# A change to a kernel

A Trainium2 kernel in raw Bass. Each change is traced through the code before it is run; then its result is given, and at the end why.

## The inputs

From the reference program:

~~~python
kernel_name = 'mk_seq_preln_d1_jaxref_r2_c3e78d'
~~~

The reference program's inputs, by name, type and shape:

~~~text
L0_attn_x: float32 [2, 8192, 512]
L0_attn_Wq: float32 [512, 512]
L0_attn_bq: float32 [512]
L0_attn_Wk: float32 [512, 512]
L0_attn_bk: float32 [512]
L0_attn_Wv: float32 [512, 512]
L0_attn_bv: float32 [512]
L0_attn_Wg1: float32 [512, 16]
L0_attn_bg1: float32 [16]
L0_attn_Wg2: float32 [16, 512]
L0_attn_bg2: float32 [512]
L0_ffn_router_w: float32 [64, 512]
L0_ffn_w_gate: float32 [64, 512, 384]
L0_ffn_w_up: float32 [64, 512, 384]
L0_ffn_w_down: float32 [64, 384, 512]
L0_ffn_ws_gate_up: float32 [512, 768]
L0_ffn_ws_down: float32 [384, 512]
~~~

## The kernel

This version passes the check below. Parts that the changes do not touch are left out, as marked.

~~~python
import math
from contextlib import ExitStack
import concourse.bass as bass
from concourse import mybir
ACT = mybir.ActivationFunctionType
ALU = mybir.AluOpType
AX = mybir.AxisListType
f32, f32r, bf16, i32 = mybir.dt.float32, mybir.dt.float32r, mybir.dt.bfloat16, mybir.dt.int32
P = 128
DIM = 512
KC = DIM // P
H, D = 16, 32
C = 64
HC = C // 2
# ... lines 15 to 20 left out
NCH = TB // C
NBLK = NTOK // TB
E, TOPK, CAP = 64, 8, 256
F = 384
# ... lines 25 to 29 left out
SCALE = 1.0 / math.sqrt(D)
# ... lines 31 to 33 left out
WPART = KC * F
WCOLS = 3 * WPART
PIECES = ([slice(i * WPART // 2, (i + 1) * WPART // 2) for i in range(4)]
          + [slice(2 * WPART + i * DIM, 2 * WPART + (i + 1) * DIM) for i in range(FC)])
# ... lines 38 to 44 left out
        self.sem, self.n, self.early = sem, n, early
# ... lines 46 to 49 left out
        self.pair, self.odd = pair, odd
    def value(self, event, k=None, back=0):
        k = event.n - 1 if k is None else k
        return self.pair * (2 * event.n) + event.after(self.odd - back, k)
# ... lines 54 to 58 left out
def layer_kernel(nc, x, Wq, bq, Wk, bk, Wv, bv, Wg1, bg1, Wg2, bg2, router_w, w_gate, w_up, w_down,
# ... lines 60 to 66 left out
    with nc.allow_non_contiguous_dma(reason="small weights and per-row pieces"):
# ... lines 68 to 72 left out
def phase_tokens(nc, x_rows, Wq, bq, Wk, bk, Wv, bv, Wg1, bg1, Wg2, bg2, router_w, ws_gate_up,
                 ws_down, out_rows, norm_rows, table_dram):
    ctx = ExitStack()
    with ctx:
        def sb(name, shape, dt=f32):
            return ctx.enter_context(nc.sbuf_tensor(name, shape, dt))
        def sem(name):
            return ctx.enter_context(nc.semaphore(name))
        ident = sb("ident", [P, P])
        causal = sb("causal", [P, C])
        decay_mask = sb("decay_mask", [P, P])
        seg_start = sb("seg_start", [P, TB])
        before = sb("before", [P, P], bf16)
# ... lines 86 to 124 left out
        S = sb("S", [P, KC, D])
        U = sb("U", [P, KC, D])
        R = sb("R", [P, NCH, KC, D])
        MX = [sb(f"MX{i}", [P, 8]) for i in range(2)]
        PR = [sb(f"PR{i}", [P, 8, C]) for i in range(2)]
        SU = [sb(f"SU{i}", [P, 8]) for i in range(2)]
        RU = [sb(f"RU{i}", [P, 8]) for i in range(2)]
        AM = [sb(f"AM{i}", [P, 4, P]) for i in range(2)]
        WT = [sb(f"WT{i}", [P, 4, P]) for i in range(2)]
# ... lines 134 to 138 left out
        rs2 = sb("rs2", [P, NT])
        XR = sb("XR", [P, NT, ROW])
        LT = sb("LT", [E, TB])
        LG = sb("LG", [P, NT, E])
        rmx = sb("rmx", [P, NT])
        PB = sb("PB", [P, NT, E])
        rsu = sb("rsu", [P, NT])
        rre = sb("rre", [P, NT])
        top = sb("top", [P, NT, 8])
        RP = sb("RP", [P, NT, E])
        M = sb("M", [P, NT, E], bf16)
        PW = sb("PW", [P, NT, E])
        PO = sb("PO", [P, NT, E])
        VA = sb("VA", [P, NT, E])
        T1 = sb("T1", [P, NT, E])
        T2 = sb("T2", [P, NT, E])
        carry = sb("carry", [P, E])
        key8 = sb("key8", [P, NT, 8])
        slot8 = sb("slot8", [P, NT, 8], i32)
        tokf = sb("tokf", [P, NT])
        toki = sb("toki", [P, NT], i32)
        TG = sb("TG", [P, TB])
        WG = sb("WG", [P, TB])
        HT = [sb(f"HT{i}", [P, FC, TB], f32r) for i in "hl"]
        bank = [ctx.enter_context(nc.psum_tensor(f"bank{i}", [P, 512], f32)) for i in range(GB)]
        sa = ctx.enter_context(nc.psum_tensor("sa", [P, 2, 512], f32))
        pt_bank = ctx.enter_context(nc.psum_tensor("pt_bank", [P, 512], f32))
        ot_bank = ctx.enter_context(nc.psum_tensor("ot_bank", [P, 512], f32))
        begun = sem("begun")
        consts_made = sem("consts_made")
        consts_done = sem("consts_done")
        gate_clear = sem("gate_clear")
        weights_in = sem("weights_in")
        table_clear = sem("table_clear")
        rw_turned = sem("rw_turned")
        rw_ready = sem("rw_ready")
        w_high = sem("w_high")
        w_low = sem("w_low")
        pool_chain = sem("pool_chain")
        pe_apart, dve_apart, pool_apart = (sem(f"{e}_apart") for e in ("pe", "dve", "pool"))
        primed = []
        def event(name, n=1):
            primed.append(Event(sem(name), n, n))
            return primed[-1]
        x_loaded = event("x_loaded", 16)
        rows_stored = event("rows_stored", 16)
        out_stored = event("out_stored", 16)
        scattered = Event(sem("scattered"), 16 * TOPK * NT, 0)
        slots_used = event("slots_used")
        var1_ready = event("var1_ready")
        rstd1_ready = event("rstd1_ready")
        shift1_ready = event("shift1_ready")
        xn_ready = event("xn_ready")
        xt_filled = event("xt_filled", 2)
        xh_ready = event("xh_ready", 2)
        xl_ready = event("xl_ready", 2)
        g1_filled = event("g1_filled")
        g1_tanh = event("g1_tanh", 2)
        s1_ready = event("s1_ready")
        g2_filled = event("g2_filled", 2)
        th_ready = event("th_ready", 4)
        al_ready = event("al_ready")
        q_filled = event("q_filled", 2)
        q_ready = event("q_ready", 4)
        k_filled = event("k_filled", 2)
        k_ready = event("k_ready", 4)
        fs_ready = event("fs_ready")
        inverted = event("inverted")
        qd_half = event("qd_half")
        kd_half = event("kd_half")
        qd_ready = event("qd_ready")
        kd_ready = event("kd_ready")
        v_filled = event("v_filled", 2)
        v_ready = event("v_ready", 2)
        ktok_filled = event("ktok_filled", 2)
        ktok_ready = event("ktok_ready", 2)
# ... lines 215 to 221 stand in the diff
        exped = event("exped", 4)
        p_ready = event("p_ready", 4)
        pt_filled = event("pt_filled", 4)
        w_ready = event("w_ready", 4)
        o_first = event("o_first", 4)
        ot_filled = event("ot_filled", 4)
        ot_evac = event("ot_evac", 4)
        at_filled = event("at_filled", 2)
        x2_ready = event("x2_ready", 2)
        var2_ready = event("var2_ready", 2)
        rstd2_ready = event("rstd2_ready", 2)
        x2n_ready = event("x2n_ready", 2)
        x2t_filled = event("x2t_filled", 2)
        x2h_ready = event("x2h_ready", 2)
        x2l_ready = event("x2l_ready", 2)
        rl_filled = event("rl_filled")
        lt_ready = event("lt_ready")
        rlt_filled = event("rlt_filled")
        logits_shifted = event("logits_shifted")
        router_exped = event("router_exped")
        m_ready = event("m_ready")
        rows_ready = event("rows_ready")
        pos_filled = event("pos_filled")
        pos_used = event("pos_used")
        slots_ready = event("slots_ready")
        gu_filled = event("gu_filled", 3)
        gu_tanh = event("gu_tanh", 3)
        gu_ready = event("gu_ready", 3)
        hh_ready = event("hh_ready", 3)
        hl_ready = event("hl_ready", 3)
        dn_filled = event("dn_filled", 2)
        out_ready = event("out_ready", 2)
        dve_chain = sem("dve_chain")
        READ = {"DK": (dk_used, 0), "G1": (g1_tanh, 1),
                "Qa": (q_ready, 1), "Qb": (q_ready, 3), "G2a": (th_ready, 1), "G2b": (th_ready, 3),
                "Ka": (k_ready, 1), "Kb": (k_ready, 3), "ATr0": (x2_ready, 0), "ATr1": (x2_ready, 1),
                "V0": (v_ready, 0), "V1": (v_ready, 1), "KTok0": (ktok_ready, 0), "KTok1": (ktok_ready, 1),
                "X2Ta": (x2l_ready, 0), "X2Tb": (x2l_ready, 1), "RL": (lt_ready, 0),
                "RLT": (logits_shifted, 0), "GU0": (gu_ready, 0),
                "GU1": (gu_ready, 1), "GU2": (gu_ready, 2), "DN0": (out_ready, 0), "DN1": (out_ready, 1)}
        XT_BANK = (sa[:, 0, :], pt_bank[:, :])
        S_COLS, A_COLS = slice(0, 4 * C), slice(4 * C, 8 * C)
        POS_COLS = slice(2 * P, 2 * P + 3 * E)
        def bank_of(job):
            return bank[BANK_OF[job]]
        def pieces_of(w, chunks, width):
            return [w[:, 0:chunks, i:i + TB] for i in range(0, width, TB)]
        stages = [QT[0], QT[1], KT[0], KT[1], QD, KD, V, X2, KTok, AL, EX]
        staged = []
        for w, src, chunks, width in ((wq, Wq, KC, DIM), (wk, Wk, KC, DIM), (wv, Wv, KC, DIM),
                                      (wsgu, ws_gate_up, KC, 2 * F), (wsd, ws_down, FC, DIM)):
            rows = src.rearrange("(c p) n -> p c n", p=P)
            for i, (high, low) in enumerate(zip(pieces_of(w[0], chunks, width), pieces_of(w[1], chunks, width))):
                st = stages[len(staged)]
                st = (st[:, :, :].rearrange("p a b -> p (a b)")[:, 0:chunks * TB].rearrange("p (c n) -> p c n", c=chunks))
                staged.append((st, high, low, rows[:, :, i * TB:(i + 1) * TB]))
        wg1_f = XR[:, 1, 0:KC * GP].rearrange("p (c n) -> p c n", c=KC)
        rw = XR[0:E, 0, 0:DIM]
        staged.append((wg1_f, wg1[0][:, :, :], wg1[1][:, :, :], None))
        WEIGHT_DMAS = 8
        piece_in = [sem(f"piece_in{i}") for i in range(len(staged) - 1)]
        block = ctx.enter_context(nc.Block())
        @block.sync
        def _(sp):
            def load_x(t):
                sp.dma_start(X[t.buf][:, :, :], x_rows[t.pair * 2 + t.odd, :, :, :]).then_inc(x_loaded.sem, 16)
            sp.wait_ge(begun, 1)
            load_x(Turn(0, 0))
            for (dst, _, _, src), come in zip(staged[:-1], piece_in):
                sp.dma_start(dst, src).then_inc(come, 16)
            sp.wait_ge(gate_clear, 1)
            sp.dma_start(wg1_f[:, :, 0:GH], Wg1.rearrange("(c p) n -> p c n", p=P)).then_inc(weights_in, 16)
            sp.dma_start(wg2[0:GH, :], Wg2).then_inc(weights_in, 16)
            sp.dma_start(rw, router_w).then_inc(weights_in, 16)
            for dst, src in ((bq4, bq), (bk4, bk), (b2, bg2)):
# ... lines 297 to 322 left out
        def _(pool):
# ... lines 324 to 339 left out
            for h in range(2):
                link(nc.gpsimd.affine_select(out=causal[h * C:(h + 1) * C, :], in_=causal[h * C:(h + 1) * C, :],
                                             compare_op=ALU.is_ge, fill=NEG, base=0, pattern=[[-1, C]],
                                             channel_multiplier=1))
            link(nc.gpsimd.memset(decay_mask[:, :], math.sqrt(D)))
            for h in range(2):
                link(nc.gpsimd.affine_select(out=decay_mask[h * C:(h + 1) * C, :],
                                             in_=decay_mask[h * C:(h + 1) * C, :], compare_op=ALU.is_gt,
                                             fill=0.0, base=0, pattern=[[0, 2], [1, C]], channel_multiplier=-1))
# ... lines 349 to 357 left out
            link(nc.gpsimd.memset(seg_start[:, :].rearrange("p (s t) -> p s t", t=HC)[:, :, 0:1], 1.0))
# ... lines 359 to 371 left out
            def decayed_q(t):
# ... lines 373 to 379 left out
                first = QD[:, :, :].rearrange("p c (n s) -> p (c n) s", s=C)[:, :, 0:HC]
                r = AL[:, :, :].rearrange("p c (n s) -> p (c n) s", s=C)[:, :, HC - 1]
                nc.gpsimd.tensor_tensor(first, first, bc(r, HC), ALU.mult).then_inc(qd_ready.sem, 1)
            def decayed_k(t):
                pool.wait_ge(k_ready.sem, t.value(k_ready))
                pool.wait_ge(inverted.sem, t.value(inverted))
                pool.wait_ge(scored.sem, t.value(scored, back=1))
# ... lines 387 to 391 left out
                first = KD[:, :, :].rearrange("p c (n s) -> p (c n) s", s=C)[:, :, 0:HC]
                m = FS[t.buf][:, :, :, 0].rearrange("p c n -> p (c n)")
                nc.gpsimd.tensor_tensor(first, first, bc(m, HC), ALU.mult).then_inc(kd_ready.sem, 1)
# ... lines 395 to 420 left out
        def _(act):
# ... lines 422 to 454 left out
            def ktok_evac(t, k):
                act.wait_ge(ktok_filled.sem, t.value(ktok_filled, k))
                act.wait_ge(dk_filled.sem, t.value(dk_filled, back=1))
                nc.scalar.activation(KTok[:, k, :], bank_of(f"KTok{k}")[:, :], ACT.Copy,
                                     scale=math.sqrt(D)).then_inc(ktok_ready.sem, 1)
# ... lines 460 to 565 left out
        def _(pe):
            seen = []
            def take(job, t, jobs):
                at = jobs.index(job)
                mine = BANK_OF[job]
                prior = [j for j in jobs[:at] if BANK_OF[j] == mine]
# ... lines 572 to 579 left out
                owner = t if (name not in PROJECT or jobs is PROJECT) else t.next()
                pe.wait_ge(ev.sem, owner.value(ev, k, back=back))
                return bank_of(job)
            def split_product(out, stationary, moving, first=True, last=True):
                (sh, sl), (mh, ml) = stationary, moving
                nc.tensor.matmul(out, sh, mh, start=first, stop=False)
                nc.tensor.matmul(out, sh, ml, start=False, stop=False)
                return nc.tensor.matmul(out, sl, mh, start=False, stop=last)
            def both(pair, *at):
                return [p[at] for p in pair]
            ALL = slice(None)
            def xt(t, k):
                b = XT_BANK[k]
                pe.wait_ge(xn_ready.sem, t.value(xn_ready))
                for a in range(2):
                    for tile in range(NT):
                        last = nc.tensor.transpose(b[:, a * TB + tile * P:a * TB + (tile + 1) * P],
                                                   XN[:, tile, (2 * k + a) * P:(2 * k + a + 1) * P], ident[:, :])
                last.then_inc(xt_filled.sem, 1)
            def gate1(t, jobs=JOBS):
                b = take("G1", t, jobs)
                o = t if jobs is PROJECT else t.next()
                pe.wait_ge(xl_ready.sem, o.value(xl_ready))
                for c in range(KC):
                    last = split_product(b[0:GP, 0:TB], both(wg1, ALL, c, ALL), both(XT, ALL, c, ALL), c == 0, c == KC - 1)
                last.then_inc(g1_filled.sem, 1)
            def gate2(t, k, jobs=JOBS):
                b = take("G2a" if k == 0 else "G2b", t, jobs)
                o = t if jobs is PROJECT else t.next()
                pe.wait_ge(s1_ready.sem, o.value(s1_ready))
                for a in range(2):
                    m = 2 * k + a
                    last = nc.tensor.matmul(b[:, a * TB:(a + 1) * TB], wg2[:, m * P:(m + 1) * P], s1[:, :], start=True, stop=True)
                last.then_inc(g2_filled.sem, 1)
            def project(t, k, w, filled, names, jobs=JOBS, parts=(0, 1)):
                b = take(names[k], t, jobs) if 0 in parts else bank_of(names[k])
                for a in parts:
                    m = 2 * k + a
                    for c in range(KC):
                        last = split_product(b[:, a * TB:(a + 1) * TB], both(w, ALL, c, slice(m * P, (m + 1) * P)),
                                             both(XT, ALL, c, ALL), c == 0, c == KC - 1)
                if 1 in parts:
                    last.then_inc(filled.sem, 1)
            def values(t, tile, jobs=JOBS, chunks=range(KC)):
                b = take(f"V{tile}", t, jobs) if 0 in chunks else bank_of(f"V{tile}")
                for c in chunks:
                    last = split_product(b[:, :], both(XT, ALL, c, slice(tile * P, (tile + 1) * P)), both(wv, ALL, c, ALL),
                                         c == 0, c == KC - 1)
                if KC - 1 in chunks:
                    last.then_inc(v_filled.sem, 1)
            def ktok(t, tile, jobs=JOBS):
                b = take(f"KTok{tile}", t, jobs)
                o = t if jobs is PROJECT else t.next()
                pe.wait_ge(kd_ready.sem, o.value(kd_ready))
                for g in range(KC):
                    last = nc.tensor.transpose(b[:, g * P:(g + 1) * P], KD[:, g, tile * P:(tile + 1) * P], ident[:, :])
                last.then_inc(ktok_filled.sem, 1)
            def state_updates(t, odd, jobs=JOBS):
                o = t if jobs is PROJECT else t.next()
                pe.wait_ge(ktok_ready.sem, o.value(ktok_ready))
                pe.wait_ge(v_ready.sem, o.value(v_ready))
                if odd == 0:
                    b = take("DK", t, jobs)
                else:
                    b = bank_of("DK")
                    pe.wait_ge(dk_filled.sem, o.value(dk_filled, 0))
                apart(pe, pe_apart)
                rows = slice(C * odd, C * odd + C)
                for c in range(odd, NCH, 2):
                    for h in range(H):
                        g, r = divmod(h, 4)
                        col = (c * KC + g) * D
                        last = nc.tensor.matmul(b[D * r:D * r + D, col:col + D],
                                                KTok[rows, c // 2, h * D:(h + 1) * D],
                                                V[rows, c // 2, h * D:(h + 1) * D], start=True, stop=True)
                last.then_inc(dk_filled.sem, 1)
# ... lines 656 to 695 stand in the diff
                if u == 0:
                    pe.wait_ge(xl_ready.sem, t.next().value(xl_ready, 1))
                for hp in range(4):
                    last = nc.tensor.transpose(pt_bank[:, hp * P:(hp + 1) * P],
                                               PR[u % 2][:, 2 * hp:2 * hp + 2, :].rearrange("p a b -> p (a b)"), ident[:, :])
                last.then_inc(pt_filled.sem, 1)
            def outputs(t, u):
                tile, half = divmod(u, 2)
                pe.wait_ge(w_ready.sem, t.value(w_ready, u))
                if u % 2 == 0:
                    pe.wait_ge(r_ready.sem, t.value(r_ready, 2 * tile + 1))
                pe.wait_ge(ot_evac.sem, t.value(ot_evac, u - 1))
                if u == 0:
                    pe.wait_ge(pos_used.sem, t.value(pos_used, back=1))
                apart(pe, pe_apart)
                def intra(cc):
# ... lines 712 to 721 stand in the diff
                for cc in range(2):
                    c = 2 * tile + cc
                    for gl in range(2):
                        g = 2 * half + gl
                        col = gl * P + C * cc
                        for r in range(4):
                            nc.tensor.matmul(ot_bank[D * r:D * r + D, col:col + C], R[D * r:D * r + D, c, g, :],
                                             QD[D * r:D * r + D, g, c * C:(c + 1) * C],
                                             start=False, stop=(cc == 0), skip_group_check=True)
                pe.wait_ge(o_first.sem, t.value(o_first, u))
                apart(pe, pe_apart)
                intra(1).then_inc(ot_filled.sem, 1)
            def turn_out(t, tile):
                b = take(f"ATr{tile}", t, JOBS)
                pe.wait_ge(ot_evac.sem, t.value(ot_evac, 2 * tile + 1))
                for g in range(KC):
                    last = nc.tensor.transpose(b[:, g * P:(g + 1) * P], OTs[tile][:, g, :], ident[:, :])
                last.then_inc(at_filled.sem, 1)
            def x2t(t, tile):
                pe.wait_ge(x2n_ready.sem, t.value(x2n_ready, tile))
                for k in range(2):
                    name = "X2Ta" if k == 0 else "X2Tb"
                    b = take(name, t, JOBS) if tile == 0 else bank_of(name)
                    for a in range(2):
                        last = nc.tensor.transpose(b[:, a * TB + tile * P:a * TB + (tile + 1) * P],
                                                   XR[:, tile, (2 * k + a) * P:(2 * k + a + 1) * P], ident[:, :])
                    if tile == NT - 1:
                        last.then_inc(x2t_filled.sem, 1)
            def router(t):
                b = take("RL", t, JOBS)
                for c in range(KC):
                    if c % 2 == 0:
                        pe.wait_ge(x2l_ready.sem, t.value(x2l_ready, c // 2))
                    last = split_product(b[0:E, 0:TB], both(rwT, ALL, c, ALL), both(XT, ALL, c, ALL), c == 0, c == KC - 1)
                last.then_inc(rl_filled.sem, 1)
            def turn_logits(t):
                b = take("RLT", t, JOBS)
                pe.wait_ge(lt_ready.sem, t.value(lt_ready))
                apart(pe, pe_apart)
                for tile in range(NT):
                    last = nc.tensor.transpose(b[:, tile * E:(tile + 1) * E], LT[:, tile * P:(tile + 1) * P], ident[0:E, 0:E])
                last.then_inc(rlt_filled.sem, 1)
            def positions(t):
                b = ot_bank[:, POS_COLS]
                pe.wait_ge(m_ready.sem, t.value(m_ready))
                pe.wait_ge(pos_used.sem, t.value(pos_used, back=1))
                pe.wait_ge(ot_evac.sem, t.value(ot_evac))
                nc.tensor.matmul(b[:, 0:E], before[:, :], M[:, 0, :], start=True, stop=True)
                nc.tensor.matmul(b[:, E:2 * E], ones_b[:, :], M[:, 0, :], start=True, stop=False)
                nc.tensor.matmul(b[:, E:2 * E], before[:, :], M[:, 1, :], start=False, stop=True)
                nc.tensor.matmul(b[:, 2 * E:3 * E], ones_b[:, :], M[:, 0, :], start=True, stop=False)
                nc.tensor.matmul(b[:, 2 * E:3 * E], ones_b[:, :], M[:, 1, :], start=False, stop=True).then_inc(pos_filled.sem, 1)
            def gate_up(t, m):
                b = take(f"GU{m}", t, JOBS)
                for a in range(2):
                    for c in range(KC):
                        last = split_product(b[:, a * TB:(a + 1) * TB],
                                             both(wsgu, ALL, c, slice(a * F + m * P, a * F + (m + 1) * P)),
                                             both(XT, ALL, c, ALL), c == 0, c == KC - 1)
                last.then_inc(gu_filled.sem, 1)
            def down(t, tile, parts=range(FC)):
                b = take(f"DN{tile}", t, JOBS) if 0 in parts else bank_of(f"DN{tile}")
                for m in parts:
                    pe.wait_ge(hl_ready.sem, t.value(hl_ready, m))
                    last = split_product(b[:, :], both(HT, ALL, m, slice(tile * P, (tile + 1) * P)), both(wsd, ALL, m, ALL),
                                         m == 0, m == FC - 1)
                if FC - 1 in parts:
                    last.then_inc(dn_filled.sem, 1)
            pe.wait_ge(consts_made, 1)
            pe.wait_ge(consts_done, 1)
            pe.wait_ge(weights_in, 16 * WEIGHT_DMAS)
            for c in range(KC):
                last = nc.tensor.transpose(bank[0][:, c * E:(c + 1) * E], rw[:, c * P:(c + 1) * P], ident[0:E, 0:E])
            last.then_inc(rw_turned, 1)
            pe.wait_ge(rw_ready, 4)
            pe.wait_ge(w_low, len(staged) + 1)
# ... lines 798 to 869 left out
        def _(dve):
# ... lines 871 to 880 left out
            def mid(ap, n):
                return ap.unsqueeze(1).to_broadcast([ap.shape[0], n, ap.shape[1]])
            def segs(ap):
                return ap.rearrange("p c (s t) -> p (c s) t", t=HC)
            def norm1(t):
                dve.wait_ge(x_loaded.sem, t.value(x_loaded))
                for k in range(NT):
                    ins = v.bn_stats(st1[:, k, :], X[t.buf][:, k, :])
                link(ins)
                apart(dve, dve_apart)
                for k in range(NT):
                    ins = v.bn_aggr(mv1[:, k, :], st1[:, k, :])
                link(ins)
                v.tensor_scalar(ve1[:, :], mv1[:, :, 1], EPS, None, ALU.add).then_inc(var1_ready.sem, 1)
            def shift1(t):
                dve.wait_ge(rstd1_ready.sem, t.value(rstd1_ready))
                dve.wait_ge(xn_ready.sem, t.value(xn_ready, back=1))
                v.scalar_tensor_tensor(sh1[:, :], mv1[:, :, 0], -1.0, rs1[:, :], ALU.mult, ALU.mult).then_inc(shift1_ready.sem, 1)
            def silu1(t):
                dve.wait_ge(g1_tanh.sem, t.value(g1_tanh))
                dve.wait_ge(g2_filled.sem, t.value(g2_filled, back=1))
                v.scalar_tensor_tensor(s1[:, :], t1[:, :], 1.0, z1[:, :], ALU.add, ALU.mult).then_inc(s1_ready.sem, 1)
            def decays(t):
                dve.wait_ge(al_ready.sem, t.value(al_ready))
                dve.wait_ge(qd_ready.sem, t.value(qd_ready, back=1))
                v.memset(segs(EX[:, :, :])[:, :, 0:1], 0.0)
                link(v.tensor_copy(segs(EX[:, :, :])[:, :, 1:HC], segs(AL[:, :, :])[:, :, 0:HC - 1]))
                for m in range(KC):
                    ins = v.tensor_tensor_scan(EX[:, m, :], EX[:, m, :], seg_start[:, :], 0.0, ALU.mult, ALU.add)
                link(ins)
                link(v.tensor_tensor(AL[:, :, :], EX[:, :, :], AL[:, :, :], ALU.mult))
            def products(t):
                v.tensor_copy(FS[t.buf][:, :, :, :].rearrange("p c n a -> p (c n a)"),
                              segs(AL[:, :, :])[:, :, HC - 1]).then_inc(fs_ready.sem, 1)
                dve.wait_ge(fs_ready.sem, t.value(fs_ready))
            def inverse(t, m):
                ins = v.reciprocal(AL[:, m, :], AL[:, m, :])
                if m == KC - 1:
                    ins.then_inc(inverted.sem, 1)
                else:
                    link(ins)
            def values(t, k):
                dve.wait_ge(v_filled.sem, t.value(v_filled, k))
                if k == 0:
                    dve.wait_ge(ot_filled.sem, t.value(ot_filled, back=1))
                    dve.wait_ge(dk_filled.sem, t.value(dk_filled, back=1))
                v.tensor_tensor(V[:, k, :], bank_of(f"V{k}")[:, :], bvb[:, :], ALU.add).then_inc(v_ready.sem, 1)
            def state(t, chunks):
                dve.wait_ge(dk_filled.sem, t.value(dk_filled))
                dve.wait_ge(ot_filled.sem, t.value(ot_filled, back=1))
                for c in chunks:
                    mid_f, end_f = FS[t.buf][:, :, c, 0], FS[t.buf][:, :, c, 1]
                    if c == 0:
                        ins = v.scalar_tensor_tensor(R[:, c, :, :], S[:, :, :], keep[:, bass.ds(t.pair * 2 + t.odd, 1)],
                                                     bc(mid_f, D), ALU.mult, ALU.mult)
                    else:
                        ins = v.tensor_tensor(R[:, c, :, :], S[:, :, :], bc(mid_f, D), ALU.mult)
                    ins.then_inc(r_ready.sem, 1)
                    dve.wait_ge(r_ready.sem, t.value(r_ready, c))
                    dk = bank_of("DK")[:, c * P:(c + 1) * P].rearrange("p (g e) -> p g e", g=KC)
                    ins = v.tensor_tensor(U[:, :, :], R[:, c, :, :], dk, ALU.add)
                    if c == NCH - 1:
                        ins.then_inc(dk_used.sem, 1)
                        dve.wait_ge(dk_used.sem, t.value(dk_used))
                    else:
                        link(ins)
                    link(v.tensor_tensor(S[:, :, :], U[:, :, :], bc(end_f, D), ALU.mult))
            def softmax_a(t, u):
                b = u % 2
                dve.wait_ge(scored.sem, t.value(scored, u))
                if u >= 2:
                    dve.wait_ge(pt_filled.sem, t.value(pt_filled, u - 2))
                else:
                    dve.wait_ge(pt_filled.sem, t.value(pt_filled, back=1))
                mask = causal[:, :].unsqueeze(1).unsqueeze(1).to_broadcast([P, 2, 4, C])
                link(v.tensor_tensor(PR[b][:, :, :].rearrange("p (x n) k -> p x n k", x=2),
# ... lines 957 to 963 stand in the diff
                b = u % 2
                dve.wait_ge(exped.sem, t.value(exped, u))
                link(v.reciprocal(RU[b][:, :], SU[b][:, :]))
                v.tensor_tensor(PR[b][:, :, :], PR[b][:, :, :], bc(RU[b][:, :], C), ALU.mult).then_inc(p_ready.sem, 1)
            def weights(t, u):
                dve.wait_ge(pt_filled.sem, t.value(pt_filled, u))
                dve.wait_ge(a_masked.sem, t.value(a_masked, u))
                if u >= 2:
                    dve.wait_ge(ot_filled.sem, t.value(ot_filled, u - 2))
                else:
                    dve.wait_ge(ot_filled.sem, t.value(ot_filled, back=1))
                v.tensor_tensor(WT[u % 2][:, :, :], pt_bank[:, :].rearrange("p (n k) -> p n k", k=P), AM[u % 2][:, :, :],
                                ALU.add).then_inc(w_ready.sem, 1)
            def residual(t, k):
                dve.wait_ge(at_filled.sem, t.value(at_filled, k))
                if k == 0:
                    dve.wait_ge(out_stored.sem, t.value(out_stored, back=1))
                v.tensor_tensor(X2[:, k, :], bank_of(f"ATr{k}")[:, :], X[t.buf][:, k, :], ALU.add).then_inc(x2_ready.sem, 1)
                dve.wait_ge(x2_ready.sem, t.value(x2_ready, k))
                link(v.bn_stats(st2[:, k, :], X2[:, k, :]))
                apart(dve, dve_apart)
                link(v.bn_aggr(mv2[:, k, :], st2[:, k, :]))
                v.tensor_scalar(ve2[:, k:k + 1], mv2[:, k, 1:2], EPS, None, ALU.add).then_inc(var2_ready.sem, 1)
            def norm2(t, k):
                dve.wait_ge(rstd2_ready.sem, t.value(rstd2_ready, k))
                if k == 0:
                    dve.wait_ge(rows_stored.sem, t.value(rows_stored, back=1))
                    dve.wait_ge(x2t_filled.sem, t.value(x2t_filled, back=1))
                v.tensor_scalar(XR[:, k, 0:DIM], X2[:, k, :], mv2[:, k, 0:1], rs2[:, k:k + 1],
                                ALU.subtract, ALU.mult).then_inc(x2n_ready.sem, 1)
            def route_a(t):
                dve.wait_ge(rlt_filled.sem, t.value(rlt_filled))
                lg = bank_of("RLT")[:, 0:NT * E].rearrange("p (a b) -> p a b", a=NT)
                link(v.tensor_reduce(rmx[:, :], lg, AX.X, ALU.max))
                v.tensor_tensor(LG[:, :, :], lg, bc(rmx[:, :], E), ALU.subtract).then_inc(logits_shifted.sem, 1)
            def route_b(t):
                dve.wait_ge(router_exped.sem, t.value(router_exped))
                link(v.tensor_reduce(rsu[:, :], PB[:, :, :], AX.X, ALU.add))
                link(v.reciprocal(rre[:, :], rsu[:, :]))
                link(v.tensor_tensor(PB[:, :, :], PB[:, :, :], bc(rre[:, :], E), ALU.mult))
                apart(dve, dve_apart)
                for k in range(NT):
                    ins = v.max(top[:, k, :], PB[:, k, :])
                link(ins)
                apart(dve, dve_apart)
                for k in range(NT):
                    ins = v.match_replace(RP[:, k, :], top[:, k, :], PB[:, k, :], -1.0)
                link(ins)
                dve.wait_ge(pos_filled.sem, t.value(pos_filled, back=1))
                v.tensor_tensor(M[:, :, :], RP[:, :, :], PB[:, :, :], ALU.is_lt).then_inc(m_ready.sem, 1)
                dve.wait_ge(m_ready.sem, t.value(m_ready))
                link(v.tensor_tensor(PW[:, :, :], PB[:, :, :], M[:, :, :], ALU.mult))
                link(v.tensor_reduce(rsu[:, :], PW[:, :, :], AX.X, ALU.add))
                link(v.reciprocal(rre[:, :], rsu[:, :]))
                v.tensor_tensor(XR[:, :, DIM:ROW], PW[:, :, :], bc(rre[:, :], E), ALU.mult).then_inc(rows_ready.sem, 1)
            def route_c(t):
                dve.wait_ge(pos_filled.sem, t.value(pos_filled))
                b = ot_bank[:, POS_COLS]
                link(v.tensor_tensor(PO[:, :, :], b[:, 0:NT * E].rearrange("p (a b) -> p a b", a=NT), mid(carry[:, :], NT), ALU.add))
                v.tensor_tensor(carry[:, :], carry[:, :], b[:, NT * E:(NT + 1) * E], ALU.add).then_inc(pos_used.sem, 1)
                v.scalar_tensor_tensor(VA[:, :, :], PO[:, :, :], float(CAP), M[:, :, :], ALU.is_lt, ALU.mult)
                link(v.tensor_scalar(T1[:, :, :], PO[:, :, :], float(P), float(P * P - 1), ALU.is_ge, ALU.mult))
                link(v.scalar_tensor_tensor(T2[:, :, :], PO[:, :, :], float(P), T1[:, :, :], ALU.mult, ALU.subtract))
                link(v.tensor_tensor(T1[:, :, :], T2[:, :, :], mid(slot_base[:, :], NT), ALU.add))
                link(v.tensor_scalar(T2[:, :, :], T1[:, :, :], -1.0, float(NOWHERE), ALU.mult, ALU.add))
                link(v.tensor_tensor(T1[:, :, :], T2[:, :, :], VA[:, :, :], ALU.mult))
                apart(dve, dve_apart)
                for k in range(NT):
                    ins = v.max(key8[:, k, :], T1[:, k, :])
                link(ins)
                dve.wait_ge(slots_used.sem, t.value(slots_used, back=1))
                v.tensor_copy(toki[:, :], tokf[:, :])
                v.tensor_scalar(slot8[:, :, :], key8[:, :, :], -1.0, float(NOWHERE), ALU.mult, ALU.add).then_inc(slots_ready.sem, 1)
                dve.wait_ge(slots_ready.sem, t.value(slots_ready))
                link(v.tensor_scalar(tokf[:, :], tokf[:, :], float(TB), None, ALU.add))
            def low_part(filled, ready, t, k, source):
                dve.wait_ge(filled.sem, t.value(filled, k))
                half = slice(2 * k, 2 * k + 2)
                v.tensor_tensor(XT[1][:, half, :], source.rearrange("p (a b) -> p a b", a=2),
                                XT[0][:, half, :].bitcast(f32), ALU.subtract).then_inc(ready.sem, 1)
# ... lines 1044 to 1064 left out
            v.memset(sa[:, :, :], 0.0)
# ... lines 1066 to 1085 left out
            products(t)
# ... lines 1087 to 1094 left out
            with dve.Fori(0, NBLK // 2) as pair:
                for odd in range(2):
# ... lines 1097 to 1109 left out
                    products(n)
# ... lines 1111 to 1143 left out
def phase_experts(nc, w_gate, w_up, w_down, out_flat, norm_dram, table_dram):
    ctx = ExitStack()
    with ctx:
        def sb(name, shape, dt=f32):
            return ctx.enter_context(nc.sbuf_tensor(name, shape, dt))
        def sem(name):
            return ctx.enter_context(nc.semaphore(name))
# ... lines 1151 to 1167 left out
        bank = [ctx.enter_context(nc.psum_tensor(f"ebank{i}", [P, 512], f32)) for i in range(7)]
        TURN, HID, DOWN = (0, 1), (2, 3, 4), (5, 6)
        primed = []
        def event(name, n=1):
            primed.append(Event(sem(name), n, n))
            return primed[-1]
# ... lines 1174 to 1307 left out
        def _(pe):
# ... lines 1309 to 1317 left out
            with pe.Fori(0, E // 2) as pair:
                for odd in range(2):
# ... lines 1320 to 1322 left out
                    for m in range(FC):
                        pe.wait_ge(hf_ready.sem, t.value(hf_ready, m, back=1))
                        for a in range(2):
                            for c in range(KC):
                                at = a * WPART + c * F + m * P
                                high, low = WH[odd][:, at:at + P], WL[odd][:, at:at + P]
# ... lines 1329 to 1334 left out
                    for m, k in ((0, 0), (1, 0), (0, 1), (1, 1), (2, 0), (2, 1)):
# ... lines 1336 to 1339 left out
                        at = 2 * WPART + m * DIM
                        high, low = HH[:, m, k * P:(k + 1) * P], HL[:, m, k * P:(k + 1) * P]
                        for i, (h, w) in enumerate(((high, WH), (high, WL), (low, WH))):
                            last = nc.tensor.matmul(bank[DOWN[k]][:, :], h, w[odd][:, at:at + DIM],
# ... lines 1344 to 1347 left out
        def _(dve):
# ... lines 1349 to 1364 left out
            def xl(t):
                for k in range(ST):
                    dve.wait_ge(xh_ready.sem, t.value(xh_ready, k))
                    part = slice(k * P, (k + 1) * P)
                    v.tensor_tensor(XL[t.buf][:, :, part], bank[TURN[k]][:, :].rearrange("p (c s) -> p c s", c=KC),
                                    XH[t.buf][:, :, part].bitcast(f32), ALU.subtract).then_inc(xl_ready.sem, 1)
# ... lines 1371 to 1423 left out
~~~

## The check

Each version is built for the chip and then run in the instruction-level simulator with its race detector on. The run must end, and the outputs must be finite and agree with the reference within bounds. A version can fail by a data race, a semaphore race, a deadlock, NaN or inf, wrong values, a read of memory that it has not written, or a refusal by the build. The simulator fills memory that was never written with NaN and refuses most reads of bytes that still belong to an earlier tile.

## Change 1, to the kernel above

~~~diff
--- before.py
+++ after.py
@@ -215,7 +215,7 @@
         dk_filled = event("dk_filled", 2)
         r_ready = event("r_ready", 4)
         dk_used = event("dk_used")
-        a_first = event("a_first", 4)
+        first_rows = event("first_rows", 4)
         scored = event("scored", 4)
         a_masked = event("a_masked", 4)
         max_ready = event("max_ready", 4)
@@ -656,40 +656,36 @@
             def scores(t, u):
                 tile, half = divmod(u, 2)
                 q, k, qd, kd = QT[t.buf], KT[t.buf], QD, KD
-                def inter(rs):
+                def products(r0):
                     for gl in range(2):
+                        g = 2 * half + gl
                         for cc in range(2):
                             at = (2 * tile + cc) * C
-                            for kh in range(2):
-                                for r in rs:
-                                    rows, g = slice(D * r, D * r + D), 2 * half + gl
-                                    part = C * cc + HC * kh
-                                    col = A_COLS.start + (2 * (r // 2) + gl) * C
-                                    last = nc.tensor.matmul(sa[part:part + HC, r % 2, col + HC * kh:col + C],
-                                                            kd[rows, g, at + HC * kh:at + HC * kh + HC],
-                                                            qd[rows, g, at + HC * kh:at + C], start=True, stop=True)
+                            for part in range(2):
+                                for r in (r0, r0 + 1):
+                                    rows, h2 = slice(D * r, D * r + D), r // 2
+                                    row, col = C * cc + HC * part, A_COLS.start + (2 * gl + h2) * C
+                                    nc.tensor.matmul(sa[row:row + HC, r % 2, col + HC * part:col + C],
+                                                     kd[rows, g, at + HC * part:at + HC * part + HC],
+                                                     qd[rows, g, at + HC * part:at + C], start=True, stop=True)
+                            for part in range(2):
+                                for r in (r0, r0 + 1):
+                                    rows, h2 = slice(D * r, D * r + D), r // 2
+                                    row, col = C * h2 + HC * part, S_COLS.start + (2 * gl + cc) * C
+                                    last = nc.tensor.matmul(sa[row:row + HC, r % 2, col:col + HC * (part + 1)],
+                                                            q[rows, g, at + HC * part:at + HC * part + HC],
+                                                            k[rows, g, at:at + HC * (part + 1)], start=True, stop=True)
                     return last
-                def intra():
-                    for gl in range(2):
-                        for cc in range(2):
-                            at = (2 * tile + cc) * C
-                            for r in range(4):
-                                rows, g = slice(D * r, D * r + D), 2 * half + gl
-                                part = C * (r % 2)
-                                col = S_COLS.start + (2 * gl + cc) * C
-                                nc.tensor.matmul(sa[part:part + C, r // 2, col:col + C], q[rows, g, at:at + C],
-                                                 k[rows, g, at:at + C], start=True, stop=True)
                 if u == 0:
                     pe.wait_ge(qd_ready.sem, t.value(qd_ready))
                     pe.wait_ge(kd_ready.sem, t.value(kd_ready))
                     pe.wait_ge(xl_ready.sem, t.next().value(xl_ready, 0))
                 pe.wait_ge(a_masked.sem, t.value(a_masked, u - 1))
                 apart(pe, pe_apart)
-                inter((0, 1)).then_inc(a_first.sem, 1)
-                intra()
-                pe.wait_ge(a_first.sem, t.value(a_first, u))
+                products(0).then_inc(first_rows.sem, 1)
+                pe.wait_ge(first_rows.sem, t.value(first_rows, u))
                 apart(pe, pe_apart)
-                inter((2, 3)).then_inc(scored.sem, 1)
+                products(2).then_inc(scored.sem, 1)
             def turn_probs(t, u):
                 pe.wait_ge(p_ready.sem, t.value(p_ready, u))
                 pe.wait_ge(w_ready.sem, t.value(w_ready, u - 1) if u else t.value(w_ready, back=1))
@@ -712,10 +708,10 @@
                     rows = slice(C * cc, C * cc + C)
                     for gl in range(2):
                         for r in range(4):
-                            h, pair = 4 * (2 * half + gl) + r, 2 * (r // 2) + gl
+                            h, pair = 4 * (2 * half + gl) + r, 2 * (r % 2) + gl
                             col = gl * P + C * cc
                             last = nc.tensor.matmul(ot_bank[D * r:D * r + D, col:col + C], V[rows, tile, h * D:(h + 1) * D],
-                                                    WT[u % 2][rows, pair, C * (r % 2):C * (r % 2) + C],
+                                                    WT[u % 2][rows, pair, C * (r // 2):C * (r // 2) + C],
                                                     start=(cc == 0 and gl == 0), stop=(cc == 1), skip_group_check=True)
                     return last
                 intra(0).then_inc(o_first.sem, 1)
@@ -957,7 +953,7 @@
                                      sa[:, :, S_COLS].rearrange("p x (n k) -> p x n k", k=C), mask, ALU.add))
                 v.tensor_reduce(MX[b][:, :], PR[b][:, :, :], AX.X, ALU.max, negate=True).then_inc(max_ready.sem, 1)
                 later = decay_mask[:, 0:C].unsqueeze(1).unsqueeze(1).to_broadcast([P, 2, 4, C])
-                v.tensor_tensor(AM[b][:, :, :].rearrange("p n (x k) -> p x n k", x=2),
+                v.tensor_tensor(AM[b][:, :, :].rearrange("p (y n) (x k) -> p y (n x) k", y=2, x=2),
                                 sa[:, :, A_COLS].rearrange("p x (n k) -> p x n k", k=C), later,
                                 ALU.mult).then_inc(a_masked.sem, 1)
             def softmax_b(t, u):
~~~

### Trace

1. Hunks in order.
 - Event `a_first` (n=4) becomes `first_rows` (n=4).
 - `scores`: `inter`/`intra` merge into `products(r0)`, writing `sa` in both `S_COLS` and `A_COLS`. The S bank index goes from `r // 2` to `r % 2`. S row halves go from `r % 2` to `r // 2`. The A block index goes from `2 * (r // 2) + gl` to `2 * gl + h2`. Each S block is now written in two 32-row parts, with only 32 columns for the first.
 - `outputs`: `pair` becomes `2 * (r % 2) + gl`, and the `WT` column half becomes `C * (r // 2)`.
 - `softmax_a`: the rearrange of the `AM` output changes.

2. Names. In the printed code `a_first` occurs only at its definition and twice in `scores`; all three are replaced. `products` is nested inside `scores` under the tensor engine's function, while the DVE's `products(t)` is a separate local of another function. The loop variables `part`, `row`, `h2` and `g` do not overwrite `q`, `k`, `qd` or `kd`. Whether an omitted line names `a_first` cannot be seen.

3. Semaphore counts. Each `scores(t, u)` increments `first_rows` once and then waits for `t.value(first_rows, u)`. With u = 0..3 that is four per turn, matching n=4. The increment sits on the last matmul of `products(0)`: gl=1, cc=1, part=1, r=1. The Trainium skill says matmuls complete in program order, so this one increment covers all 32 matmuls of the call (2 gl × 2 cc × 2 parts × 2 r × 2 kinds). The wait follows its producer on the same queue, so no cycle forms.

4. Do two row tiles meet in one PSUM bank?
 - In `products(0)`, r=0 reads partitions 0–31 and writes `sa[..., 0, ...]`; r=1 reads 32–63 and writes `sa[..., 1, ...]`. Each bank sees one row tile.
 - In `products(2)`, r=2 takes bank 0 and r=3 takes bank 1, after `pe.wait_ge(first_rows.sem, ...)` and `apart`.
 - Within a call, one row tile writes different column tiles of one bank; the skill's PSUM page allows that for disjoint partitions.
 - The S writes, which formerly put r=0 and r=1 together in bank 0, are now split by bank as well. No conflict arises inside a call.

5. Does the next u collide with DVE reads or the earlier row tile? `scores(t, u)` waits for `a_masked` of u-1. That increment is on the DVE operation reading `A_COLS`, and the S read before it is wrapped in `link`. `a_masked` of u-1 also lies behind `scored` of u-1, so row tiles 2 and 3 are finished before 0 and 1 restart. For u=0 the printed waits on the prior turn's `a_masked` and on `xl_ready` of the next turn stand unchanged, so the XT use of bank 0 has been read. Ordered.

6. Operand legality. The new S matmul has K=32 and M=32, with N=32 (part 0) or 64 (part 1). Its output starts at partition `64*h2 + 32*part`, one of 0, 32, 64, 96, and its operands start at 32r. Both fit the tile positions of the array. S columns end at 3·64+64 = 256; A columns end at 256+3·64+64 = 512. Both stay in one 2 KiB bank.

7. S values. Row `64*h2 + 32*part + i` holds query `32*part + i`; the columns hold keys 0 to `32*(part+1)-1`. For part 0, keys 32–63 of the block are not written: rows 0–31 and 64–95, columns 32–63 of every S block. `softmax_a` still reads them. Are these bytes never written?
 - `v.memset(sa[:, :, :], 0.0)` gives both banks data first, and the `xt` transposes later fill all 512 columns of bank 0 (2 × TB, TB=256).
 - `start=True` clears written-bits over the bank and quadrant but keeps the data, as the skill states. So bank 1 reads zeros and bank 0 reads transposed normalised input. Both are finite.

8. Can the leftover values reach the softmax? The `causal` mask keeps `p - j >= 0` in each 64-row half and otherwise fills `NEG`. The unwritten cells have p ≤ 31 and j ≥ 32, so all receive `NEG` by addition. The leftovers in bank 0 are layer-normalised entries of 512, with magnitude at most about 22.6, comparable to scores that the mask already had to suppress. The value of `NEG` is not printed; as a mask for full scores it must dominate such numbers. The row maximum comes from allowed keys, and masked exponentials vanish. This ends in correct probabilities, on that reading of `NEG`.

9. A leftovers. Part 1 leaves rows 32–63, columns 0–31 of a block unwritten; `decay_mask` keeps only j > p, so finite leftovers there are multiplied by 0. The geometry inside a block matches the old one.

10. Does the probability layout still match its consumer?
 - `PR` takes index `4*(r%2) + 2*gl + cc`. `turn_probs` transposes pairs `2*hp, 2*hp+1`, so `hp = 2*(r%2) + gl`, with cc and key going to the rows and `64*h2 + query` to the columns.
 - `outputs` reads `pair = 2*(r%2) + gl`, columns `C*(r//2)`, rows `C*cc`. Trial: r=2, gl=1 has bank 0, hp=1 and columns 64–127; the reader takes pair 1, offset 64. Trial: r=1, gl=0 gives hp=2, offset 0; the reader agrees.
 - The per-row reciprocal acts on each (row, PR index) alone, so relabelling heads does not mix sums. The exp itself is in omitted lines.

11. Does `AM` use the same layout? The input `sa[:, :, A_COLS]` has bank r%2 and block `2*gl + h2`. The output view `p (y n) (x k) -> p y (n x) k` gives y = r%2, n = gl, x = h2, so pair `2*(r%2) + gl` and column half h2: equal to step 10. Strides: n steps 128, x steps 64 with count 2, so `(n x)` merges to step 64, count 4; y steps 256. The shape is [P, 2, 4, C], equal to `later` and the input. One operand is in PSUM and one in SBUF, within the DVE rule of one PSUM tensor input.

12. `weights` adds `pt_bank` and `AM` elementwise, both now in the new layout, and writes `WT`, which only `outputs` reads in the printed code. The accumulation flags in `outputs` are untouched; loop order over gl, r and cc is the same, so the bank's start pattern is unchanged.

13. Weighing. No fault was found. The riskiest access is the DVE's read of the unwritten upper corner of each S block, closed by the `sa` memset together with the additive `causal` mask. The remaining doubt is the unseen `NEG` and the unseen exp. The forecast is that the version passes.

Verdict before the run: it passes the check (chance of passing: 90 in 100).

### Result

The version passed the check. It also gave the right result on a Trainium2 chip.

## Why change 1 passed

A near version failed with a data race:

~~~text
PsumBankConflict: PSUM bank conflict (core 0): PE WRITE(sa) and the earlier PE WRITE(sa) both use PSUM bank 4, partitions 64-95, and nothing orders them: the earlier instruction is PE instruction #241 and engine PE is only synchronized with PE instructions through #224. PSUM collision: two Tensor Engine matmuls from different row tiles (stationary operands at SBUF partitions 0 and 32, tiling mode 32x32) write the same PSUM bank quadrant (partitions 64-95 and 64-95) without ordering. The PE array runs different row tiles of one tiling mode concurrently; on trn2 this is NRT error 1004 (PSUM_COLLISION) at 4 or more fp32 columns per matmul and silently wrong sums at 1-2 columns.
[cut]
~~~

From that version to this one (the hunks that bear on the fault; 3 others are left out):

~~~diff
--- before.py
+++ after.py
@@ -657,29 +657,24 @@
                 tile, half = divmod(u, 2)
                 q, k, qd, kd = QT[t.buf], KT[t.buf], QD, KD
-                def inter(rs):
+                def products(r0):
                     for gl in range(2):
+                        g = 2 * half + gl
                         for cc in range(2):
                             at = (2 * tile + cc) * C
-                            for kh in range(2):
-                                for r in rs:
-                                    rows, g = slice(D * r, D * r + D), 2 * half + gl
-                                    part = C * cc + HC * kh
-                                    col = A_COLS.start + (2 * (r // 2) + gl) * C
-                                    last = nc.tensor.matmul(sa[part:part + HC, r % 2, col + HC * kh:col + C],
-                                                            kd[rows, g, at + HC * kh:at + HC * kh + HC],
-                                                            qd[rows, g, at + HC * kh:at + C], start=True, stop=True)
+                            for part in range(2):
+                                for r in (r0, r0 + 1):
+                                    rows, h2 = slice(D * r, D * r + D), r // 2
+                                    row, col = C * cc + HC * part, A_COLS.start + (2 * gl + h2) * C
+                                    nc.tensor.matmul(sa[row:row + HC, r % 2, col + HC * part:col + C],
+                                                     kd[rows, g, at + HC * part:at + HC * part + HC],
+                                                     qd[rows, g, at + HC * part:at + C], start=True, stop=True)
+                            for part in range(2):
+                                for r in (r0, r0 + 1):
+                                    rows, h2 = slice(D * r, D * r + D), r // 2
+                                    row, col = C * h2 + HC * part, S_COLS.start + (2 * gl + cc) * C
+                                    last = nc.tensor.matmul(sa[row:row + HC, r % 2, col:col + HC * (part + 1)],
+                                                            q[rows, g, at + HC * part:at + HC * part + HC],
+                                                            k[rows, g, at:at + HC * (part + 1)], start=True, stop=True)
                     return last
-                def intra():
-                    for gl in range(2):
-                        for cc in range(2):
-                            at = (2 * tile + cc) * C
-                            col = S_COLS.start + (2 * gl + cc) * C
-                            for qh in range(2):
-                                for r in range(4):
-                                    rows, g = slice(D * r, D * r + D), 2 * half + gl
-                                    part = C * (r % 2) + HC * qh
-                                    nc.tensor.matmul(sa[part:part + HC, r // 2, col:col + HC * (qh + 1)],
-                                                     q[rows, g, at + HC * qh:at + HC * qh + HC],
-                                                     k[rows, g, at:at + HC * (qh + 1)], start=True, stop=True)
                 if u == 0:
                     pe.wait_ge(qd_ready.sem, t.value(qd_ready))
@@ -688,9 +683,8 @@
                 pe.wait_ge(a_masked.sem, t.value(a_masked, u - 1))
                 apart(pe, pe_apart)
-                inter((0, 1)).then_inc(a_first.sem, 1)
-                intra()
-                pe.wait_ge(a_first.sem, t.value(a_first, u))
+                products(0).then_inc(first_rows.sem, 1)
+                pe.wait_ge(first_rows.sem, t.value(first_rows, u))
                 apart(pe, pe_apart)
-                inter((2, 3)).then_inc(scored.sem, 1)
+                products(2).then_inc(scored.sem, 1)
             def turn_probs(t, u):
                 pe.wait_ge(p_ready.sem, t.value(p_ready, u))
~~~

The easiest place to break is two row tiles meeting in one bank and quadrant of `sa`. In this version every write selects its bank with `r % 2`, and one `products(r0)` call uses only `for r in (r0, r0 + 1)`. Each bank therefore receives one row tile per call. `pe.wait_ge(first_rows.sem, t.value(first_rows, u))`, followed by `apart`, separates rows 0 and 1 from rows 2 and 3.

The near version ran `intra()` after `inter((0, 1))` with no wait between them, and put its S products at `sa[part:part + HC, r // 2, ...]`. The likely pair is the `inter` write of r=0, cc=1, kh=0 (bank 0 of `sa`, partitions 64-95, stationary at 0) and the `intra` write of r=1, qh=0 (same bank and partitions, stationary at 32). This matches the message's "partitions 64-95" and "partitions 0 and 32, tiling mode 32x32"; the message does not name the source lines.

The rule, in the message and in the Trainium skill's PSUM page, is that different row tiles of one tiling mode must not write one bank and quadrant unordered. The starting kernel has the same `r // 2` overlap, but its S products write 64 rows (`part:part + C`). That likely puts them in another tiling mode than the 32-row A products, which would explain why it passed.

The trace in hindsight. The forecast was right. Step 4 decided it: r=0 and r=1 go to different banks, and rows 2 and 3 follow the `first_rows` wait. It did not discuss tiling modes, but one row tile per bank closes the risk regardless.



Steps 7 and 8 rested on left-out values: TB=256 and the size of `NEG`. Step 2 could not see the omitted lines for `a_first`, step 10 left the exp unseen, and step 5 relied on `link`, `apart` and `Event.after`, whose definitions are not printed. The pass, in the simulator and on the chip, settles that the mask suppresses the unwritten corners well enough for these inputs, and that the renamed event builds.

To carry over. When matmuls are cut to 32 output rows so that they share a tiling mode with neighbouring matmuls, list for each bank and quadrant which row tiles write it with no PE wait that covers the earlier matmuls between them; more than one needs another bank or quadrant, such a wait or an explicit drain.
